# Grouped 3x3 convolution MLP, residual, then non-local attention with batch norm

A Trainium2 kernel in raw Bass, and a series of changes to it. Each change is traced through the code, then its result is given.

The kernel processes sixteen images of 512 channels by 32 by 32 pixels, with one instruction stream per engine and semaphores as the only ordering between them. For each image the PE runs eight slots of grouped 3x3 convolution into a hidden layer and back (`hidden_mid`, `hidden_stacked`, `hidden_outer`, `hidden_ends`, `dx`), and Vector writes the sum of that result, its bias and the image to `x1`. The kernel then projects `x1` to theta, phi and g, forms scores, applies a softmax with its row maximum, and writes the attended, batch-normalised sum back to `x1` for storing. Float32r products are made from high and low parts: Scalar rounds, and Vector or Pool subtracts. `arena` is shared in time by `tp_hi`, `tp_lo`, `pt_hi`, `pt_lo`, `g_hi`, `g_lo` and by the stacked image bands that Pool's DMAs copy for the next image.

## The inputs

The reference program's inputs, by name, type and shape:

~~~text
x: float32 [16, 512, 32, 32]
L0_conv_w1: float32 [32, 64, 144]
L0_conv_b1: float32 [2048]
L0_conv_w2: float32 [32, 16, 64]
L0_conv_b2: float32 [512]
L1_conv_theta_w: float32 [128, 512]
L1_conv_theta_b: float32 [128]
L1_conv_phi_w: float32 [128, 512]
L1_conv_phi_b: float32 [128]
L1_conv_g_w: float32 [128, 512]
L1_conv_g_b: float32 [128]
L1_conv_w_w: float32 [512, 128]
L1_conv_w_b: float32 [512]
L1_conv_bn_gamma: float32 [512]
L1_conv_bn_beta: float32 [512]
L1_conv_bn_mean: float32 [512]
L1_conv_bn_var: float32 [512]
~~~

## The kernel

This version passes the check below.

~~~python
import concourse.bass as bass
from concourse import mybir
from contextlib import ExitStack
F32 = mybir.dt.float32
F32R = mybir.dt.float32r
ALU = mybir.AluOpType
ACT = mybir.ActivationFunctionType
AX = mybir.AxisListType
P = 128
BATCH, CHANNELS, SIDE = 16, 512, 32
PIXELS = SIDE * SIDE
PITCH = SIDE + 2
PADDED = PITCH * PITCH
BLOCKS = CHANNELS // P
HALF = PIXELS // 2
HALF_ROWS = SIDE // 2
HIDDEN, MODEL_CH, WINDOW = 64, 16, 144
MODELS = 32
GROUPS = BLOCKS
PAIRS = 4
SLOTS = 2 * GROUPS
GROUP_CHUNKS = 9
SHIFTS = [(0, 0)] + [(r, c) for r in (-1, 0, 1) for c in (-1, 0, 1) if (r, c) != (0, 0)]
QBLOCKS = PIXELS // P
QUARTER = 2 * P
QUARTERS = PIXELS // QUARTER
ROWS_HELD = 4
ARRIVAL = (1, 3, 0, 2)
BY_VECTOR = 2
BAND = 32
STACK_ROWS = 3 * BAND
BN_EPS = 1e-5
def pair_order(s):
    return (0, 1, 2, 3) if s == 0 else (0, 3, 1, 2)
def conv_attention(nc, x, w1_rows, w2_t, proj_t, ww, per_channel, out):
    with ExitStack() as ctx:
        def sb(name, shape, dt=F32):
            return ctx.enter_context(nc.sbuf_tensor(name, shape, dt))
        def sem(name):
            return ctx.enter_context(nc.semaphore(name))
        xp = sb("xp", [P, BLOCKS, PADDED])
        xp_hi = sb("xp_hi", [P, BLOCKS, PADDED], F32R)
        xp_lo = sb("xp_lo", [P, BLOCKS, PADDED], F32R)
        x1 = sb("x1", [P, BLOCKS, PIXELS])
        x1_hi = sb("x1_hi", [P, BLOCKS, PIXELS], F32R)
        x1_lo = sb("x1_lo", [P, BLOCKS, PIXELS], F32R)
        hidden = sb("hidden", [P, PAIRS, HALF])
        w_first = sb("w_first", [P, GROUPS, PAIRS, HIDDEN])
        w_last = sb("w_last", [P, GROUPS, PAIRS, HIDDEN])
        w_mid_hi = sb("w_mid_hi", [P, GROUPS, PAIRS, P], F32R)
        w_mid_lo = sb("w_mid_lo", [P, GROUPS, PAIRS, P], F32R)
        w2s = sb("w2s", [P, GROUPS * PAIRS, 2 * MODEL_CH])
        wp_hi = sb("wp_hi", [P, 3, BLOCKS, P], F32R)
        wp_lo = sb("wp_lo", [P, 3, BLOCKS, P], F32R)
        ww_hi = sb("ww_hi", [P, CHANNELS], F32R)
        ww_lo = sb("ww_lo", [P, CHANNELS], F32R)
        w_stack = sb("w_stack", [STACK_ROWS, GROUPS, 3, HIDDEN], F32R)
        arena = sb("arena", [P, 10 * PIXELS], F32R)
        probs = sb("probs", [P, 2, PIXELS])
        y_hi = sb("y_hi", [P, QUARTER], F32R)
        y_lo = sb("y_lo", [P, QUARTER], F32R)
        ident = sb("ident", [P, P])
        columns = sb("columns", [P, per_channel.shape[1]])
        b1s, b2s, pbs = columns[:, 0:16], columns[:, 16:20], columns[:, 20:23]
        bn = columns[:, 23:43].rearrange("p (v k) -> p v k", v=5)
        inv = sb("inv", [P, BLOCKS])
        shift = sb("shift", [P, BLOCKS])
        bn_a = sb("bn_a", [P, BLOCKS])
        bn_b = sb("bn_b", [P, BLOCKS])
        neg_max = sb("neg_max", [P, 2])
        row_sum = sb("row_sum", [P, ROWS_HELD])
        row_inv = sb("row_inv", [P, ROWS_HELD])
        held = sb("held", [P, GROUPS + 2])
        def in_arena(at, blocks, cols):
            return arena[:, at * PIXELS:at * PIXELS + blocks * cols].rearrange("p (b c) -> p b c", b=blocks)
        tp_hi, tp_lo = in_arena(0, 2, PIXELS), in_arena(2, 2, PIXELS)
        pt_hi, pt_lo = in_arena(4, QBLOCKS, QUARTER), in_arena(6, QBLOCKS, QUARTER)
        g_hi, g_lo = in_arena(8, QBLOCKS, P), in_arena(9, QBLOCKS, P)
        LOW, HIGH = 0, 1
        def stack_of(grp, band):
            at = (2 * ((grp - 1) % GROUPS) + band) * PADDED
            return arena[0:STACK_ROWS, at:at + PADDED]
        def stack_block(grp):
            return (GROUP_CHUNKS * grp + 2) % BLOCKS
        assert 2 * PADDED <= 4 * PIXELS
        assert 2 * GROUPS * PADDED <= 10 * PIXELS
        hidden_halves = hidden[:, :, :].rearrange("p q n -> p (q n)").rearrange("p (s n) -> p s n", s=2)
        softmax_rows = [probs[:, 0, :], probs[:, 1, :], hidden_halves[:, 0, :], hidden_halves[:, 1, :]]
        g_t = hidden_halves[:, 1, :]
        def stage(n, a):
            whole = isinstance(n, int) and n == 0
            return softmax_rows[a if whole else min(a, 2)]
        mid_raw = x1[:, 0:2, :].rearrange("p k n -> p (k n)").rearrange("p (g q m) -> p g q m", g=GROUPS, q=PAIRS)
        w_stack_raw = x1[0:STACK_ROWS, 0, 0:3 * GROUPS * HIDDEN].rearrange(
            "p (g v d) -> p g v d", g=GROUPS, v=3)
        wp_raw = x1[:, 2:4, :].rearrange("p k n -> p (k n)")[:, 0:3 * BLOCKS * P].rearrange(
            "p (w k o) -> p w k o", w=3, k=BLOCKS)
        ww_raw = x1[:, 3, PIXELS - BLOCKS * P:PIXELS].rearrange("p (k o) -> p k o", k=BLOCKS)
        ps = ctx.enter_context(nc.psum_tensor("ps", [P, 8, HALF], F32))
        BANK_T, BANK_Y, BANK_DX = 4, 6, 7
        def y_bank(j):
            return BANK_Y + j % 2
        def z_bank(j, v):
            return y_bank(j + 1 - v)
        score_banks = [ps[:, 0:2, :], ps[:, 2:4, :]]
        def padded(t, k):
            return t[:, k, :].rearrange("p (h w) -> p h w", w=PITCH)
        padded_all = xp[:, :, :].rearrange("p k (h w) -> p k h w", w=PITCH)
        def shifted_in(image, chunk, half):
            dr, dc = SHIFTS[chunk // BLOCKS]
            r0 = 1 + dr + HALF_ROWS * half
            return image.rearrange("p (h w) -> p h w", w=PITCH)[:, r0:r0 + HALF_ROWS, 1 + dc:1 + dc + SIDE]
        def shifted(t, chunk, half):
            return shifted_in(t[:, chunk % BLOCKS, :], chunk, half)
        def inside(t, k):
            return padded(t, k)[:, 1:1 + SIDE, 1:1 + SIDE]
        w_mid_loaded = sem("w_mid_loaded")
        w_l0_loaded = sem("w_l0_loaded")
        w_stack_loaded = sem("w_stack_loaded")
        w_l1_loaded = sem("w_l1_loaded")
        borders_zero = sem("borders_zero")
        w_mid_zero = sem("w_mid_zero")
        weights_zero = sem("weights_zero")
        ident_zero = sem("ident_zero")
        ident_ready = sem("ident_ready")
        w_mid_rounded = sem("w_mid_rounded")
        w_mid_split = sem("w_mid_split")
        w_stack_zero = sem("w_stack_zero")
        w_stack_rounded = sem("w_stack_rounded")
        w_stack_split = sem("w_stack_split")
        wp_rounded = sem("wp_rounded")
        wp_split = sem("wp_split")
        bn_step = sem("bn_step")
        var_ready = sem("var_ready")
        std_ready = sem("std_ready")
        ww_scaled = sem("ww_scaled")
        ww_transposed = sem("ww_transposed")
        ww_rounded = sem("ww_rounded")
        ww_split = sem("ww_split")
        x_loaded = [sem(f"x_loaded_{a}") for a in range(BLOCKS)]
        xp_copied = sem("xp_copied")
        xp_rounded = sem("xp_rounded")
        xp_split_odd = sem("xp_split_odd")
        xp_split_even = sem("xp_split_even")
        stacked = [sem(f"stacked_{g}") for g in range(GROUPS)]
        hidden_summed = sem("hidden_summed")
        hidden_ready = sem("hidden_ready")
        dx_summed = sem("dx_summed")
        x1_ready = sem("x1_ready")
        x1_rounded = sem("x1_rounded")
        x1_split = sem("x1_split")
        projected = sem("projected")
        proj_biased = sem("proj_biased")
        tp_split = sem("tp_split")
        scored = sem("scored")
        max_found = sem("max_found")
        exp_done = sem("exp_done")
        inv_done = sem("inv_done")
        normalized = sem("normalized")
        transposed = sem("transposed")
        t_rounded = sem("t_rounded")
        t_split = sem("t_split")
        y_summed = sem("y_summed")
        y_rounded = sem("y_rounded")
        y_split = sem("y_split")
        z_summed = sem("z_summed")
        out_added = sem("out_added")
        stored = [sem("stored_0"), sem("stored_1")]
        TH, PH, G = 0, 1, 2
        PROJECTIONS = [(0, TH, 4), (0, PH, 5), (1, PH, 4), (0, G, 5), (1, G, 4), (1, TH, 6)]
        TP_ORDER = [p[:2] for p in PROJECTIONS if p[1] != G]
        def proj_step(half, w):
            return [p[:2] for p in PROJECTIONS].index((half, w))
        T_PER = 2 * (QBLOCKS + 1)
        block = ctx.enter_context(nc.Block())
        @block.sync
        def _(sp):
            def load_x(n, a):
                k = ARRIVAL[a]
                sp.dma_start(stage(n, a), x[n, k * P:(k + 1) * P, :]).then_inc(x_loaded[a], 16)
            def load_first_blocks(n):
                sp.wait_ge(transposed, (n - 1) * T_PER)
                load_x(n, 0)
                load_x(n, 1)
            def store_quarter(n, j):
                sp.wait_ge(out_added, n * 8 + 2 * j + 2)
                sp.dma_start(out[n, :, j * QUARTER:(j + 1) * QUARTER].rearrange("(k p) n -> p k n", p=P),
                             x1[:, :, j * QUARTER:(j + 1) * QUARTER]).then_inc(stored[j // 2], 16)
            def batch(n, has_next, has_second):
                if has_next:
                    sp.wait_ge(dx_summed, n * SLOTS + SLOTS)
                    load_x(n + 1, 2)
                    sp.wait_ge(xp_copied, (n + 1) * BLOCKS + 3)
                    load_x(n + 1, 3)
                for j in range(QUARTERS):
                    store_quarter(n, j)
                if has_second:
                    load_first_blocks(n + 2)
            load_x(0, 0)
            load_x(0, 1)
            rows = w1_rows.rearrange("(g r) d -> r g d", g=GROUPS)
            sp.wait_ge(w_mid_zero, 1)
            for q in range(PAIRS):
                at, cut = 2 * P * q, 32 * q + 16
                sp.dma_start(mid_raw[0:cut, :, q, 0:HIDDEN], rows[at + P:at + P + cut]).then_inc(w_mid_loaded, 16)
                sp.dma_start(mid_raw[cut:P, :, q, HIDDEN:P], rows[at + P + cut:at + 2 * P]).then_inc(w_mid_loaded, 16)
            load_x(0, 2)
            load_x(0, 3)
            sp.wait_ge(weights_zero, 1)
            for q in range(PAIRS):
                at = 2 * P * q
                sp.dma_start(w_first[32 * q:P, :, q, :], rows[at + 32 * q:at + P]).then_inc(w_l0_loaded, 16)
                sp.dma_start(w_last[0:32 * q + 32, :, q, :],
                             rows[at + 2 * P:at + 2 * P + 32 * q + 32]).then_inc(w_l0_loaded, 16)
            for half in range(2):
                sp.dma_start(w2s[half * HIDDEN:(half + 1) * HIDDEN, :, half * MODEL_CH:(half + 1) * MODEL_CH],
                             w2_t[half].rearrange("m d c -> d m c")).then_inc(w_l0_loaded, 16)
            sp.dma_start(columns[:, :], per_channel).then_inc(w_l0_loaded, 16)
            for w in range(3):
                sp.dma_start(wp_raw[:, w, :, :], proj_t[w].rearrange("(k p) o -> p k o", p=P)).then_inc(w_l1_loaded, 16)
            sp.dma_start(ww_raw, ww.rearrange("(k p) o -> p k o", p=P)).then_inc(w_l1_loaded, 16)
            sp.wait_ge(w_stack_zero, 1)
            for part in range(3):
                place = w_stack_raw[part * BAND:(part + 1) * BAND]
                sp.dma_start(place[:, :, 2, :], rows[2 * P:2 * P + BAND]).then_inc(w_stack_loaded, 16)
                sp.dma_start(place[:, :, 0, :], rows[7 * P - BAND:7 * P]).then_inc(w_stack_loaded, 16)
            sp.wait_ge(xp_copied, 2)
            load_x(1, 0)
            load_x(1, 1)
            with sp.Fori(0, BATCH - 2) as n:
                batch(n, True, True)
            batch(BATCH - 2, True, False)
            batch(BATCH - 1, False, False)
            for s in stored:
                sp.wait_ge(s, 16 * 2 * BATCH)
        W_MID_DMAS, W_L0_DMAS, W_L1_DMAS = 2 * PAIRS, 2 * PAIRS + 3, 4
        @block.tensor
        def _(pe):
            mm = nc.tensor.matmul
            def hidden_mid(n, s, q):
                half, grp = divmod(s, GROUPS)
                chunk = GROUP_CHUNKS * grp + 2 * q + 1
                if s > 0:
                    pe.wait_ge(hidden_ready, (n * SLOTS + s - 1) * PAIRS + pair_order(s - 1).index(q) + 1)
                elif q < 2:
                    pe.wait_ge(xp_split_odd, n * BY_VECTOR + q + 1)
                if s == 1 and q == pair_order(0)[0]:
                    pe.wait_ge(xp_split_even, (n + 1) * (BLOCKS - BY_VECTOR))
                mid_hi, mid_lo = w_mid_hi[:, grp, q, :], w_mid_lo[:, grp, q, :]
                for i, (w, image) in enumerate(((mid_hi, xp_hi), (mid_hi, xp_lo), (mid_lo, xp_hi))):
                    mm(ps[:, q, :], w, shifted(image, chunk, half), start=(i == 0), stop=False, skip_group_check=True)
            def hidden_ends(n, s, q):
                half, grp = divmod(s, GROUPS)
                chunk = GROUP_CHUNKS * grp + 2 * q
                if s == 0 and q == 0:
                    pe.wait_ge(xp_copied, (n + 1) * BLOCKS)
                mm(ps[0:HIDDEN, q, :], w_first[:, grp, q, :], shifted(xp, chunk, half), start=False, stop=True,
                   skip_group_check=True)
                mm(ps[HIDDEN:P, q, :], w_last[:, grp, q, :], shifted(xp, chunk + 2, half), start=False, stop=True,
                   skip_group_check=True).then_inc(hidden_summed, 1)
            def hidden_stacked(n, s):
                half, grp = divmod(s, GROUPS)
                if s <= GROUPS:
                    pe.wait_ge(stacked[grp], (n + 1) * 6 * 16)
                w = w_stack[:, grp, :, :].rearrange("p v d -> p (v d)")
                for q, band, chunk, w_cols in ((0, LOW, 2, w[:, HIDDEN:3 * HIDDEN]), (3, HIGH, 6, w[:, 0:2 * HIDDEN])):
                    mm(ps[:, q, :], w_cols, shifted_in(stack_of(grp, band), GROUP_CHUNKS * grp + chunk, half),
                       start=False, stop=False, skip_group_check=True)
            def hidden_outer(n, s):
                half, grp = divmod(s, GROUPS)
                chunk = GROUP_CHUNKS * grp
                mm(ps[0:HIDDEN, 0, :], w_first[:, grp, 0, :], shifted(xp, chunk, half), start=False, stop=True,
                   skip_group_check=True).then_inc(hidden_summed, 1)
                mm(ps[HIDDEN:P, 3, :], w_last[:, grp, 3, :], shifted(xp, chunk + GROUP_CHUNKS - 1, half),
                   start=False, stop=True, skip_group_check=True).then_inc(hidden_summed, 1)
            def dx(n, s):
                pe.wait_ge(hidden_ready, n * SLOTS * PAIRS + (s + 1) * PAIRS)
                if s > 0:
                    pe.wait_ge(x1_ready, n * SLOTS + s)
                elif not (isinstance(n, int) and n == 0):
                    pe.wait_ge(out_added, n * 8)
                for q in range(PAIRS):
                    last = mm(ps[32 * q:32 * q + 32, BANK_DX, :], w2s[:, (s % GROUPS) * PAIRS + q, :],
                              hidden[:, q, :], start=True, stop=True)
                last.then_inc(dx_summed, 1)
            def project(n, half, w):
                step = proj_step(half, w)
                bank = ps[:, PROJECTIONS[step][2], :]
                if step in (0, 2):
                    pe.wait_ge(x1_split, n * SLOTS + GROUPS * (half + 1))
                if 2 <= step < 5:
                    pe.wait_ge(tp_split, n * 4 + step - 1)
                cols = slice(half * HALF, (half + 1) * HALF)
                for k in range(BLOCKS):
                    mm(bank, wp_hi[:, w, k, :], x1_hi[:, k, cols], start=(k == 0), stop=False)
                    mm(bank, wp_hi[:, w, k, :], x1_lo[:, k, cols], start=False, stop=False)
                    last = mm(bank, wp_lo[:, w, k, :], x1_hi[:, k, cols], start=False, stop=(k == BLOCKS - 1))
                last.then_inc(projected, 1)
            def scores(n, i):
                if i == 0:
                    pe.wait_ge(tp_split, n * 4 + 3)
                if i == QBLOCKS // 2:
                    pe.wait_ge(tp_split, n * 4 + 4)
                if i >= 2:
                    pe.wait_ge(exp_done, n * QBLOCKS + i - 1)
                rows = slice(i * P, (i + 1) * P)
                for half in range(2):
                    bank, cols = ps[:, 2 * (i % 2) + half, :], slice(half * HALF, (half + 1) * HALF)
                    mm(bank, tp_hi[:, TH, rows], tp_hi[:, PH, cols], start=True, stop=False)
                    mm(bank, tp_hi[:, TH, rows], tp_lo[:, PH, cols], start=False, stop=False)
                    last = mm(bank, tp_lo[:, TH, rows], tp_hi[:, PH, cols], start=False, stop=True)
                last.then_inc(scored, 1)
            def transpose(n, tau):
                for u in range(2):
                    if tau == 0:
                        src = g_t
                        if u == 0:
                            pe.wait_ge(proj_biased, n * 6 + 5)
                    else:
                        if u == 0:
                            pe.wait_ge(normalized, n * QBLOCKS + tau)
                        pe.wait_ge(t_split, n * T_PER + 2 * (tau - 1) + u + 1)
                        src = softmax_rows[(tau - 1) % ROWS_HELD]
                    for v in range(4):
                        c = (4 * u + v) * P
                        last = nc.tensor.transpose(ps[:, BANK_T + u, v * P:(v + 1) * P], src[:, c:c + P], ident[:, :])
                    last.then_inc(transposed, 1)
            def attend(n, j):
                if j > 0:
                    pe.wait_ge(out_added, n * 8 + 2 * j - 1)
                bank = ps[:, y_bank(j), 0:QUARTER]
                for m in range(QBLOCKS):
                    if m % 4 == 0:
                        pe.wait_ge(t_split, n * T_PER + 2 * (2 * j + 2) + m // 4 + 1)
                    mm(bank, g_hi[:, m, :], pt_hi[:, m, :], start=(m == 0), stop=False)
                    mm(bank, g_hi[:, m, :], pt_lo[:, m, :], start=False, stop=False)
                    last = mm(bank, g_lo[:, m, :], pt_hi[:, m, :], start=False, stop=(m == QBLOCKS - 1))
                last.then_inc(y_summed, 1)
            def output(n, j, v):
                if v == 0:
                    pe.wait_ge(y_rounded, n * QUARTERS + j + 1)
                    if j > 0:
                        pe.wait_ge(out_added, n * 8 + 2 * j)
                places = [ps[:, z_bank(j, v), e * QUARTER:(e + 1) * QUARTER] for e in range(2)]
                for e in range(2):
                    c = slice((2 * v + e) * P, (2 * v + e + 1) * P)
                    mm(places[e], ww_hi[:, c], y_hi[:, :], start=(e == 0), stop=False, skip_group_check=True)
                    mm(places[e], ww_lo[:, c], y_hi[:, :], start=False, stop=False, skip_group_check=True)
                if v == 0:
                    pe.wait_ge(y_split, n * QUARTERS + j + 1)
                for e in range(2):
                    c = slice((2 * v + e) * P, (2 * v + e + 1) * P)
                    last = mm(places[e], ww_hi[:, c], y_lo[:, :], start=False, stop=True, skip_group_check=True)
                last.then_inc(z_summed, 1)
            def image_slot(n, s):
                for q in pair_order(s - 1):
                    hidden_mid(n, s, q)
                hidden_stacked(n, s)
                hidden_outer(n, s)
                dx(n, s - 1)
                hidden_ends(n, s, 1)
                hidden_ends(n, s, 2)
            def batch(n, has_next):
                project(n, 0, TH)
                dx(n, SLOTS - 1)
                project(n, 0, PH)
                project(n, 1, PH)
                project(n, 0, G)
                scores(n, 0)
                project(n, 1, G)
                scores(n, 1)
                transpose(n, 0)
                for i in range(QBLOCKS):
                    j = i // 2
                    if i % 2 == 0:
                        if i + 2 < QBLOCKS:
                            scores(n, i + 2)
                        elif has_next:
                            hidden_mid(n + 1, 0, 0)
                            hidden_mid(n + 1, 0, 1)
                        if j > 0:
                            attend(n, j - 1)
                        transpose(n, i + 1)
                        if i == 0:
                            project(n, 1, TH)
                    else:
                        if j > 0:
                            output(n, j - 1, 0)
                        if i + 2 < QBLOCKS:
                            scores(n, i + 2)
                        elif has_next:
                            hidden_mid(n + 1, 0, 2)
                            hidden_mid(n + 1, 0, 3)
                        transpose(n, i + 1)
                        if j > 0:
                            output(n, j - 1, 1)
                if has_next:
                    hidden_ends(n + 1, 0, 0)
                    hidden_ends(n + 1, 0, 1)
                attend(n, QUARTERS - 1)
                if has_next:
                    hidden_ends(n + 1, 0, 2)
                    hidden_ends(n + 1, 0, 3)
                output(n, QUARTERS - 1, 0)
                output(n, QUARTERS - 1, 1)
                if has_next:
                    for s in range(1, SLOTS):
                        image_slot(n + 1, s)
            pe.wait_ge(w_mid_split, 1)
            for q in range(PAIRS):
                hidden_mid(0, 0, q)
            pe.wait_ge(w_l0_loaded, 16 * W_L0_DMAS)
            for q in range(PAIRS):
                hidden_ends(0, 0, q)
            pe.wait_ge(w_stack_split, 1)
            for s in range(1, GROUPS):
                pe.wait_ge(w_mid_split, s + 1)
                image_slot(0, s)
            pe.wait_ge(ident_ready, 1)
            pe.wait_ge(ww_scaled, BLOCKS)
            for k in range(BLOCKS):
                last = nc.tensor.transpose(ps[:, BANK_Y, k * P:(k + 1) * P], ww_raw[:, k, :], ident[:, :])
            last.then_inc(ww_transposed, 1)
            for s in range(GROUPS, SLOTS):
                image_slot(0, s)
            pe.wait_ge(wp_split, 1)
            pe.wait_ge(ww_split, 1)
            with pe.Fori(0, BATCH - 1) as n:
                batch(n, True)
            batch(BATCH - 1, False)
        @block.scalar
        def _(act):
            activation = nc.scalar.activation
            def relu(n, s, q):
                act.wait_ge(hidden_summed, (n * SLOTS + s) * PAIRS + pair_order(s).index(q) + 1)
                if q == 0 and s > 0:
                    act.wait_ge(dx_summed, n * SLOTS + s)
                grp = s % GROUPS
                activation(hidden[:, q, :], ps[:, q, :], ACT.Relu,
                           bias=b1s[:, grp * PAIRS + q:grp * PAIRS + q + 1]).then_inc(hidden_ready, 1)
            def round_x1(n, s):
                half, grp = divmod(s, GROUPS)
                act.wait_ge(x1_ready, n * SLOTS + s + 1)
                cols = slice(half * HALF, (half + 1) * HALF)
                nc.scalar.copy(x1_hi[:, grp, cols], x1[:, grp, cols]).then_inc(x1_rounded, 1)
            def bias_projection(n, half, w):
                step = proj_step(half, w)
                act.wait_ge(projected, n * 6 + step + 1)
                cols = slice(half * HALF, (half + 1) * HALF)
                if w == G:
                    act.wait_ge(dx_summed, n * SLOTS + SLOTS)
                dst = g_t[:, cols] if w == G else tp_hi[:, w, cols]
                activation(dst, ps[:, PROJECTIONS[step][2], :], ACT.Identity,
                           bias=pbs[:, w:w + 1]).then_inc(proj_biased, 1)
            def exp_rows(n, i):
                act.wait_ge(max_found, n * QBLOCKS + i + 1)
                if i < 3:
                    act.wait_ge(xp_copied, last_x_copied(n, i))
                else:
                    act.wait_ge(transposed, n * T_PER + 2 * (i - ROWS_HELD) + 4)
                e = slice(i % ROWS_HELD, i % ROWS_HELD + 1)
                activation(softmax_rows[i % ROWS_HELD], score_banks[i % 2], ACT.Exp,
                           bias=neg_max[:, i % 2:i % 2 + 1], accum_out=row_sum[:, e]).then_inc(exp_done, 1)
            def last_x_copied(n, i):
                if isinstance(n, int) and n == BATCH - 1:
                    return BATCH * BLOCKS
                return (n + 1) * BLOCKS + (i + 1 if i < 2 else BLOCKS)
            def round_transposed(n, tau):
                for u in range(2):
                    act.wait_ge(transposed, n * T_PER + 2 * tau + u + 1)
                    src = ps[:, BANK_T + u, :].rearrange("p (m n) -> p m n", m=4)
                    if tau == 0:
                        dst = g_hi[:, 4 * u:4 * u + 4, :]
                    else:
                        if u == 0 and tau >= 3 and tau % 2 == 1:
                            act.wait_ge(y_summed, n * QUARTERS + (tau - 1) // 2)
                        c = (tau - 1) % 2 * P
                        dst = pt_hi[:, 4 * u:4 * u + 4, c:c + P]
                    nc.scalar.copy(dst, src).then_inc(t_rounded, 1)
            def round_y(n, j):
                act.wait_ge(y_summed, n * QUARTERS + j + 1)
                if j > 0:
                    act.wait_ge(z_summed, n * 8 + 2 * j)
                nc.scalar.copy(y_hi[:, :], ps[:, y_bank(j), 0:QUARTER]).then_inc(y_rounded, 1)
            def round_image(n, a):
                act.wait_ge(xp_copied, n * BLOCKS + a + 1)
                nc.scalar.copy(xp_hi[:, ARRIVAL[a], :], xp[:, ARRIVAL[a], :]).then_inc(xp_rounded, 1)
            def image_slot(n, s):
                order = pair_order(s)
                relu(n, s, order[0])
                relu(n, s, order[1])
                round_x1(n, s - 1)
                relu(n, s, order[2])
                relu(n, s, order[3])
            def batch(n, has_next):
                bias_projection(n, 0, TH)
                round_x1(n, SLOTS - 1)
                bias_projection(n, 0, PH)
                if has_next:
                    round_image(n + 1, 0)
                bias_projection(n, 1, PH)
                if has_next:
                    round_image(n + 1, 1)
                bias_projection(n, 0, G)
                if has_next:
                    round_image(n + 1, 2)
                bias_projection(n, 1, G)
                exp_rows(n, 0)
                round_transposed(n, 0)
                exp_rows(n, 1)
                exp_rows(n, 2)
                for i in range(QBLOCKS):
                    j = i // 2
                    if i % 2 == 0 and j > 0:
                        if i + 2 < QBLOCKS:
                            exp_rows(n, i + 2)
                        round_y(n, j - 1)
                        round_transposed(n, i + 1)
                    else:
                        round_transposed(n, i + 1)
                        if i == 0:
                            bias_projection(n, 1, TH)
                        if 2 < i + 2 < QBLOCKS:
                            exp_rows(n, i + 2)
                    if i == 6 and has_next:
                        round_image(n + 1, 3)
                if has_next:
                    relu(n + 1, 0, 0)
                    relu(n + 1, 0, 1)
                round_y(n, QUARTERS - 1)
                if has_next:
                    relu(n + 1, 0, 2)
                    relu(n + 1, 0, 3)
                    for s in range(1, SLOTS):
                        image_slot(n + 1, s)
            round_image(0, 0)
            act.wait_ge(w_mid_loaded, 16 * W_MID_DMAS)
            for grp in range(GROUPS):
                nc.scalar.copy(w_mid_hi[:, grp, :, :], mid_raw[:, grp, :, :]).then_inc(w_mid_rounded, 1)
                if grp < BLOCKS - 1:
                    round_image(0, grp + 1)
            act.wait_ge(w_l0_loaded, 16 * W_L0_DMAS)
            for q in range(PAIRS):
                relu(0, 0, q)
            act.wait_ge(w_stack_loaded, 6 * 16)
            nc.scalar.copy(w_stack[:, :, :, :], w_stack_raw).then_inc(w_stack_rounded, 1)
            act.wait_ge(w_l1_loaded, 16 * W_L1_DMAS)
            nc.scalar.copy(wp_hi[:, :, :, :], wp_raw).then_inc(wp_rounded, 1)
            act.wait_ge(var_ready, 1)
            nc.scalar.sqrt(bn_b[:, :], bn_a[:, :]).then_inc(std_ready, 1)
            nc.scalar.preload_act_table(ACT.Exp)
            for s in range(1, GROUPS):
                image_slot(0, s)
            act.wait_ge(ww_transposed, 1)
            nc.scalar.copy(ww_hi[:, :], ps[:, BANK_Y, :]).then_inc(ww_rounded, 1)
            for s in range(GROUPS, SLOTS):
                image_slot(0, s)
            with act.Fori(0, BATCH - 1) as n:
                batch(n, True)
            batch(BATCH - 1, False)
        @block.vector
        def _(dve):
            stt = nc.vector.scalar_tensor_tensor
            def sum_x1(n, s):
                half, grp = divmod(s, GROUPS)
                dve.wait_ge(dx_summed, n * SLOTS + s + 1)
                image = inside(xp, grp)[:, half * HALF_ROWS:(half + 1) * HALF_ROWS, :]
                stt(out=x1[:, grp, half * HALF:(half + 1) * HALF].rearrange("p (h w) -> p h w", w=SIDE),
                    in0=ps[:, BANK_DX, :].rearrange("p (h w) -> p h w", w=SIDE), scalar=b2s[:, grp:grp + 1],
                    in1=image, op0=ALU.add, op1=ALU.add).then_inc(x1_ready, 1)
            def split_x1(n, s):
                half, grp = divmod(s, GROUPS)
                cols = slice(half * HALF, (half + 1) * HALF)
                dve.wait_ge(x1_rounded, n * SLOTS + s + 1)
                nc.vector.tensor_tensor(x1_lo[:, grp, cols], x1[:, grp, cols], x1_hi[:, grp, cols].bitcast(F32),
                                        ALU.subtract).then_inc(x1_split, 1)
            def split_projection(n, half, w):
                step = proj_step(half, w)
                dve.wait_ge(proj_biased, n * 6 + step + 1)
                cols = slice(half * HALF, (half + 1) * HALF)
                stt(out=tp_lo[:, w, cols], in0=ps[:, PROJECTIONS[step][2], :], scalar=pbs[:, w:w + 1],
                    in1=tp_hi[:, w, cols].bitcast(F32), op0=ALU.add, op1=ALU.subtract).then_inc(tp_split, 1)
            def copy_image(n, a):
                dve.wait_ge(x_loaded[a], (n + 1) * 16)
                nc.vector.tensor_copy(inside(xp, ARRIVAL[a]), stage(n, a).rearrange("p (h w) -> p h w", w=SIDE)
                                      ).then_inc(xp_copied, 1)
            def split_image(n, a):
                k = ARRIVAL[a]
                dve.wait_ge(xp_rounded, n * BLOCKS + a + 1)
                nc.vector.tensor_tensor(xp_lo[:, k, :], xp[:, k, :], xp_hi[:, k, :].bitcast(F32),
                                        ALU.subtract).then_inc(xp_split_odd, 1)
            def find_max(n, i):
                dve.wait_ge(scored, n * QBLOCKS + i + 1)
                nc.vector.tensor_reduce(neg_max[:, i % 2:i % 2 + 1], score_banks[i % 2], op=ALU.max, axis=AX.XY,
                                        negate=True).then_inc(max_found, 1)
            def invert_sum(n, i):
                e = slice(i % ROWS_HELD, i % ROWS_HELD + 1)
                dve.wait_ge(exp_done, n * QBLOCKS + i + 1)
                nc.vector.reciprocal(row_inv[:, e], row_sum[:, e]).then_inc(inv_done, 1)
            def split_transposed(n, tau):
                for u in range(2):
                    dve.wait_ge(t_rounded, n * T_PER + 2 * tau + u + 1)
                    src = ps[:, BANK_T + u, :].rearrange("p (m n) -> p m n", m=4)
                    if tau == 0:
                        hi, lo = (t[:, 4 * u:4 * u + 4, :] for t in (g_hi, g_lo))
                    else:
                        c = (tau - 1) % 2 * P
                        hi, lo = (t[:, 4 * u:4 * u + 4, c:c + P] for t in (pt_hi, pt_lo))
                    nc.vector.tensor_tensor(lo, src, hi.bitcast(F32), ALU.subtract).then_inc(t_split, 1)
            def split_y(n, j):
                dve.wait_ge(y_rounded, n * QUARTERS + j + 1)
                nc.vector.tensor_tensor(y_lo[:, :], ps[:, y_bank(j), 0:QUARTER], y_hi[:, :].bitcast(F32),
                                        ALU.subtract).then_inc(y_split, 1)
            def add_out(n, j, v):
                dve.wait_ge(z_summed, n * 8 + 2 * j + v + 1)
                for e in range(2):
                    k = 2 * v + e
                    place = x1[:, k, j * QUARTER:(j + 1) * QUARTER]
                    last = stt(out=place, in0=ps[:, z_bank(j, v), e * QUARTER:(e + 1) * QUARTER],
                               scalar=shift[:, k:k + 1], in1=place, op0=ALU.add, op1=ALU.add)
                last.then_inc(out_added, 1)
            def batch(n, has_next):
                split_projection(n, 0, TH)
                sum_x1(n, SLOTS - 1)
                split_x1(n, SLOTS - 1)
                if has_next:
                    dve.wait_ge(hidden_summed, (n + 1) * SLOTS * PAIRS)
                    copy_image(n + 1, 0)
                split_projection(n, 0, PH)
                if has_next:
                    copy_image(n + 1, 1)
                    split_image(n + 1, 0)
                    copy_image(n + 1, 2)
                split_projection(n, 1, PH)
                if has_next:
                    split_image(n + 1, 1)
                    copy_image(n + 1, 3)
                find_max(n, 0)
                invert_sum(n, 0)
                find_max(n, 1)
                split_transposed(n, 0)
                find_max(n, 2)
                invert_sum(n, 1)
                split_transposed(n, 1)
                split_projection(n, 1, TH)
                for i in range(1, QBLOCKS):
                    j = i // 2
                    if i + 1 < QBLOCKS:
                        invert_sum(n, i + 1)
                    if i % 2 == 1 and j > 0:
                        add_out(n, j - 1, 0)
                    if i + 2 < QBLOCKS:
                        find_max(n, i + 2)
                    if i % 2 == 0 and j > 0:
                        split_y(n, j - 1)
                    split_transposed(n, i + 1)
                    if i % 2 == 1 and j > 0:
                        add_out(n, j - 1, 1)
                split_y(n, QUARTERS - 1)
                add_out(n, QUARTERS - 1, 0)
                add_out(n, QUARTERS - 1, 1)
                if has_next:
                    dve.wait_ge(stored[0], (n + 1) * 32)
                    for s in range(GROUPS):
                        sum_x1(n + 1, s)
                        split_x1(n + 1, s)
                    dve.wait_ge(stored[1], (n + 1) * 32)
                    for s in range(GROUPS, SLOTS - 1):
                        sum_x1(n + 1, s)
                        split_x1(n + 1, s)
            nc.vector.memset(mid_raw, 0.0).then_inc(w_mid_zero, 1)
            dve.wait_ge(borders_zero, 1)
            copy_image(0, 0)
            copy_image(0, 1)
            split_image(0, 0)
            def split_w_mid(grp):
                dve.wait_ge(w_mid_rounded, grp + 1)
                nc.vector.tensor_tensor(w_mid_lo[:, grp, :, :], mid_raw[:, grp, :, :],
                                        w_mid_hi[:, grp, :, :].bitcast(F32), ALU.subtract).then_inc(w_mid_split, 1)
            split_w_mid(0)
            split_image(0, 1)
            copy_image(0, 2)
            copy_image(0, 3)
            split_w_mid(1)
            dve.wait_ge(w_mid_split, 2)
            nc.vector.memset(w_stack_raw, 0.0).then_inc(w_stack_zero, 1)
            for grp in range(2, GROUPS):
                split_w_mid(grp)
            dve.wait_ge(w_stack_rounded, 1)
            middle = slice(BAND, 2 * BAND)
            nc.vector.tensor_tensor(w_stack[middle], w_stack_raw[middle], w_stack[middle].bitcast(F32),
                                    ALU.subtract).then_inc(w_stack_split, 1)
            dve.wait_ge(wp_rounded, 1)
            nc.vector.tensor_tensor(wp_lo[:, :, :, :], wp_raw, wp_hi[:, :, :, :].bitcast(F32),
                                    ALU.subtract).then_inc(wp_split, 1)
            steps = [0]
            def chain(instruction):
                steps[0] += 1
                instruction.then_inc(bn_step, 1)
                dve.wait_ge(bn_step, steps[0])
            WB, GAMMA, BETA, MEAN, VAR = range(5)
            tt, ts = nc.vector.tensor_tensor, nc.vector.tensor_scalar
            dve.wait_ge(w_l0_loaded, 16 * W_L0_DMAS)
            dve.wait_ge(w_l1_loaded, 16 * W_L1_DMAS)
            ts(bn_a[:, :], bn[:, VAR, :], BN_EPS, None, ALU.add).then_inc(var_ready, 1)
            dve.wait_ge(std_ready, 1)
            chain(nc.vector.reciprocal(inv[:, :], bn_b[:, :]))
            chain(tt(bn_b[:, :], inv[:, :], inv[:, :], ALU.mult))
            chain(tt(bn_b[:, :], bn_b[:, :], bn_a[:, :], ALU.mult))
            chain(ts(bn_b[:, :], bn_b[:, :], -0.5, 1.5, ALU.mult, ALU.add))
            chain(tt(inv[:, :], inv[:, :], bn_b[:, :], ALU.mult))
            chain(tt(inv[:, :], inv[:, :], bn[:, GAMMA, :], ALU.mult))
            chain(tt(shift[:, :], bn[:, WB, :], bn[:, MEAN, :], ALU.subtract))
            chain(tt(shift[:, :], shift[:, :], inv[:, :], ALU.mult))
            chain(tt(shift[:, :], shift[:, :], bn[:, BETA, :], ALU.add))
            for k in range(BLOCKS):
                ts(ww_raw[:, k, :], ww_raw[:, k, :], inv[:, k:k + 1], None, ALU.mult).then_inc(ww_scaled, 1)
            for s in range(GROUPS - 1):
                sum_x1(0, s)
                split_x1(0, s)
            dve.wait_ge(ww_rounded, 1)
            tt(ww_lo[:, :], ps[:, BANK_Y, :], ww_hi[:, :].bitcast(F32), ALU.subtract).then_inc(ww_split, 1)
            for s in range(GROUPS - 1, SLOTS - 1):
                sum_x1(0, s)
                split_x1(0, s)
            with dve.Fori(0, BATCH - 1) as n:
                batch(n, True)
            batch(BATCH - 1, False)
        @block.gpsimd
        def _(pool):
            def normalize(n, i):
                pool.wait_ge(inv_done, n * QBLOCKS + i + 1)
                rows, e = softmax_rows[i % ROWS_HELD], slice(i % ROWS_HELD, i % ROWS_HELD + 1)
                nc.gpsimd.tensor_tensor(rows, rows, row_inv[:, e].to_broadcast([P, PIXELS]),
                                        ALU.mult).then_inc(normalized, 1)
            def split_image(n, a):
                k = ARRIVAL[a]
                pool.wait_ge(xp_rounded, n * BLOCKS + a + 1)
                nc.gpsimd.tensor_tensor(xp_lo[:, k, :], xp[:, k, :], xp_hi[:, k, :].bitcast(F32),
                                        ALU.subtract).then_inc(xp_split_even, 1)
            def hold(c):
                nc.gpsimd.tensor_tensor(held[:, c:c + 1], ident[:, 0:1], ident[:, 0:1], ALU.mult)
            def stack(n, grp):
                k = stack_block(grp)
                a = ARRIVAL.index(k)
                if a < BY_VECTOR:
                    pool.wait_ge(xp_split_odd, n * BY_VECTOR + a + 1)
                else:
                    pool.wait_ge(xp_split_even, n * (BLOCKS - BY_VECTOR) + a - BY_VECTOR + 1)
                hold(grp)
                for band, rows in enumerate((slice(0, BAND), slice(P - BAND, P))):
                    for part, image in enumerate((xp_hi, xp_hi, xp_lo)):
                        pool.dma_start(stack_of(grp, band)[part * BAND:(part + 1) * BAND, :],
                                       image[rows, k, :]).then_inc(stacked[grp], 16)
            def batch(n, has_next):
                if has_next:
                    split_image(n + 1, 2)
                normalize(n, 0)
                for i in range(1, QBLOCKS):
                    normalize(n, i)
                if has_next:
                    pool.wait_ge(scored, (n + 1) * QBLOCKS)
                    hold(GROUPS)
                    stack(n + 1, 1)
                    split_image(n + 1, 3)
                    pool.wait_ge(y_summed, (n + 1) * QUARTERS)
                    hold(GROUPS + 1)
                    for grp in (2, 3, 0):
                        stack(n + 1, grp)
            for edge in (padded_all[:, :, 0:PITCH:PITCH - 1, :], padded_all[:, :, 1:1 + SIDE, 0:PITCH:PITCH - 1]):
                last = nc.gpsimd.memset(edge, 0.0)
            last.then_inc(borders_zero, 1)
            nc.gpsimd.memset(w_first[:, :, :, :], 0.0)
            nc.gpsimd.memset(w_last[:, :, :, :], 0.0)
            nc.gpsimd.memset(w2s[:, :, :], 0.0).then_inc(weights_zero, 1)
            nc.gpsimd.memset(ident[:, :], 0.0).then_inc(ident_zero, 1)
            pool.wait_ge(ident_zero, 1)
            nc.gpsimd.affine_select(out=ident[:, :], in_=ident[:, :], compare_op=ALU.not_equal, fill=1.0, base=0,
                                    pattern=[[-1, P]], channel_multiplier=1).then_inc(ident_ready, 1)
            split_image(0, 2)
            split_image(0, 3)
            pool.wait_ge(ident_ready, 1)
            for grp in (1, 2, 3, 0):
                stack(0, grp)
            with pool.Fori(0, BATCH - 1) as n:
                batch(n, True)
            batch(BATCH - 1, False)
def kernel(x, L0_conv_w1, L0_conv_b1, L0_conv_w2, L0_conv_b2, L1_conv_theta_w, L1_conv_theta_b, L1_conv_phi_w,
           L1_conv_phi_b, L1_conv_g_w, L1_conv_g_b, L1_conv_w_w, L1_conv_w_b, L1_conv_bn_gamma, L1_conv_bn_beta,
           L1_conv_bn_mean, L1_conv_bn_var):
    import numpy as np
    import concourse.bacc as bacc
    from concourse.bass_utils import run_bass_kernel_spmd
    x = np.asarray(x)
    arrays = {
        "x": x.reshape(BATCH, CHANNELS, PIXELS),
        "w1_rows": np.asarray(L0_conv_w1).transpose(0, 2, 1).reshape(MODELS * WINDOW, HIDDEN),
        "w2_t": np.asarray(L0_conv_w2).transpose(0, 2, 1).reshape(MODELS // 2, 2, HIDDEN, MODEL_CH).transpose(1, 0, 2, 3),
        "proj_t": np.stack([np.asarray(w).T for w in (L1_conv_theta_w, L1_conv_phi_w, L1_conv_g_w)]),
        "ww": np.asarray(L1_conv_w_w),
        "per_channel": np.concatenate([np.asarray(v).reshape(-1, P) for v in (
            L0_conv_b1, L0_conv_b2, L1_conv_theta_b, L1_conv_phi_b, L1_conv_g_b, L1_conv_w_b, L1_conv_bn_gamma,
            L1_conv_bn_beta, L1_conv_bn_mean, L1_conv_bn_var)]).T,
    }
    arrays = {name: np.ascontiguousarray(a) for name, a in arrays.items()}
    nc = bacc.Bacc("TRN2", target_bir_lowering=False, num_devices=1)
    aps = {name: nc.dram_tensor(f"in_{name}", a.shape, mybir.dt.from_np(a.dtype), kind="ExternalInput").ap()
           for name, a in arrays.items()}
    out = nc.dram_tensor("out", (BATCH, CHANNELS, PIXELS), F32, kind="ExternalOutput").ap()
    conv_attention(nc, out=out, **aps)
    r = run_bass_kernel_spmd(nc, [{f"in_{name}": a for name, a in arrays.items()}], core_ids=[0])
    return r.results[0]["out"].reshape(x.shape)
~~~

## The check

Each version is built for the chip and then run in the instruction-level simulator with its race detector on. The run must end, and the outputs must be finite and agree with the reference within bounds. A version can fail by a data race (a PSUM bank conflict among them), a semaphore race, a deadlock, NaN or inf, wrong values, a read of memory that it has not written, or a refusal by the build. The simulator fills memory that was never written with NaN and refuses most reads of bytes that still belong to an earlier tile.

## Change 1, to the kernel above

~~~diff
--- before.py
+++ after.py
@@ -70,7 +70,7 @@
         neg_max = sb("neg_max", [P, 2])
         row_sum = sb("row_sum", [P, ROWS_HELD])
         row_inv = sb("row_inv", [P, ROWS_HELD])
-        held = sb("held", [P, GROUPS + 2])
+        held = sb("held", [P, 1])
         def in_arena(at, blocks, cols):
             return arena[:, at * PIXELS:at * PIXELS + blocks * cols].rearrange("p (b c) -> p b c", b=blocks)
         tp_hi, tp_lo = in_arena(0, 2, PIXELS), in_arena(2, 2, PIXELS)
@@ -738,8 +738,8 @@
                 pool.wait_ge(xp_rounded, n * BLOCKS + a + 1)
                 nc.gpsimd.tensor_tensor(xp_lo[:, k, :], xp[:, k, :], xp_hi[:, k, :].bitcast(F32),
                                         ALU.subtract).then_inc(xp_split_even, 1)
-            def hold(c):
-                nc.gpsimd.tensor_tensor(held[:, c:c + 1], ident[:, 0:1], ident[:, 0:1], ALU.mult)
+            def hold():
+                nc.gpsimd.tensor_tensor(held[:, :], ident[:, 0:1], ident[:, 0:1], ALU.mult)
             def stack(n, grp):
                 k = stack_block(grp)
                 a = ARRIVAL.index(k)
@@ -747,7 +747,7 @@
                     pool.wait_ge(xp_split_odd, n * BY_VECTOR + a + 1)
                 else:
                     pool.wait_ge(xp_split_even, n * (BLOCKS - BY_VECTOR) + a - BY_VECTOR + 1)
-                hold(grp)
+                hold()
                 for band, rows in enumerate((slice(0, BAND), slice(P - BAND, P))):
                     for part, image in enumerate((xp_hi, xp_hi, xp_lo)):
                         pool.dma_start(stack_of(grp, band)[part * BAND:(part + 1) * BAND, :],
@@ -760,11 +760,11 @@
                     normalize(n, i)
                 if has_next:
                     pool.wait_ge(scored, (n + 1) * QBLOCKS)
-                    hold(GROUPS)
+                    hold()
                     stack(n + 1, 1)
                     split_image(n + 1, 3)
                     pool.wait_ge(y_summed, (n + 1) * QUARTERS)
-                    hold(GROUPS + 1)
+                    hold()
                     for grp in (2, 3, 0):
                         stack(n + 1, grp)
             for edge in (padded_all[:, :, 0:PITCH:PITCH - 1, :], padded_all[:, :, 1:1 + SIDE, 0:PITCH:PITCH - 1]):
~~~

The change shrinks `held` from `GROUPS + 2` columns to one and makes every `hold()` write that column instead of a column of its own. Two things are to be checked: whether successive Pool writes to `held` are ordered without a semaphore wait on each other, and whether each `hold()` still stands between the waits and the DMAs of `stack` as it did.

Before the loop, Pool calls `stack(0, 1)` and then `stack(0, 2)`. Group 1 has block 3, arrival 1, so its `hold()` follows a wait for `xp_split_odd` at 2. Group 2 has block 0, arrival 2, so its `hold()` follows a wait for `xp_split_even` at 1. That count comes from Pool's own `split_image(0, 2)`, issued before the first `hold()`, so reaching it says nothing about that `hold()`.

The `tensor_tensor` in `hold()` carries no `then_inc`, and the DMAs between the two calls raise `stacked[1]`, which the PE awaits. The Trainium skill's "GPSIMD Engine Reference" says consecutive Pool instructions are no barrier between Q7 cores, and by the detector's rule queue position is no edge between these two writes either. Both calls now write the single column of `held`, and the second write is unordered against the first: a data race. On a chip each core would store the same product of `ident` twice in its own partitions, so only the detector's rule is broken.

In `stack`, the wait, `hold()` and the `dma_start` calls keep their printed order, so the second place stands.

Verdict: it fails with a data race.

Result: the version failed with a data race.

~~~text
RaceCondition: Single-core race (core 0)
WRITE(held) without proper synchronization with prior op WRITE(held) which is Pool instruction #15, but this WRITE is only synchronized with Pool instructions through #13.
Prior Instruction I-2743 :  PL TensorTensor wait:S[xp_split_odd]>=2 out=[dt.float32@held_set:[[1, 128], [1, 1]]] in=[dt.float32@ident_set:[[128, 128], [1, 1]], dt.float32@ident_set:[[128, 128], [1, 1]]] op=AluOpType.mult 
Current Instruction I-2751 :  PL TensorTensor wait:S[xp_split_even]>=1 out=[dt.float32@held_set:[[1, 128], [1, 1]]] in=[dt.float32@ident_set:[[128, 128], [1, 1]], dt.float32@ident_set:[[128, 128], [1, 1]]] op=AluOpType.mult 
~~~

## Change 2, to the kernel above

~~~diff
--- before.py
+++ after.py
@@ -70,19 +70,23 @@
         neg_max = sb("neg_max", [P, 2])
         row_sum = sb("row_sum", [P, ROWS_HELD])
         row_inv = sb("row_inv", [P, ROWS_HELD])
-        held = sb("held", [P, GROUPS + 2])
+        held = sb("held", [P, 1])
         def in_arena(at, blocks, cols):
             return arena[:, at * PIXELS:at * PIXELS + blocks * cols].rearrange("p (b c) -> p b c", b=blocks)
         tp_hi, tp_lo = in_arena(0, 2, PIXELS), in_arena(2, 2, PIXELS)
         pt_hi, pt_lo = in_arena(4, QBLOCKS, QUARTER), in_arena(6, QBLOCKS, QUARTER)
         g_hi, g_lo = in_arena(8, QBLOCKS, P), in_arena(9, QBLOCKS, P)
+        BANDS = (slice(0, BAND), slice(P - BAND, P))
         LOW, HIGH = 0, 1
+        def stack_index(grp, band):
+            return 2 * ((grp - 1) % GROUPS) + band
         def stack_of(grp, band):
-            at = (2 * ((grp - 1) % GROUPS) + band) * PADDED
+            at = stack_index(grp, band) * PADDED
             return arena[0:STACK_ROWS, at:at + PADDED]
         def stack_block(grp):
             return (GROUP_CHUNKS * grp + 2) % BLOCKS
-        assert 2 * PADDED <= 4 * PIXELS
+        STACKS_IN_TP = 3
+        assert STACKS_IN_TP * PADDED <= 4 * PIXELS
         assert 2 * GROUPS * PADDED <= 10 * PIXELS
         hidden_halves = hidden[:, :, :].rearrange("p q n -> p (q n)").rearrange("p (s n) -> p s n", s=2)
         softmax_rows = [probs[:, 0, :], probs[:, 1, :], hidden_halves[:, 0, :], hidden_halves[:, 1, :]]
@@ -738,20 +742,23 @@
                 pool.wait_ge(xp_rounded, n * BLOCKS + a + 1)
                 nc.gpsimd.tensor_tensor(xp_lo[:, k, :], xp[:, k, :], xp_hi[:, k, :].bitcast(F32),
                                         ALU.subtract).then_inc(xp_split_even, 1)
-            def hold(c):
-                nc.gpsimd.tensor_tensor(held[:, c:c + 1], ident[:, 0:1], ident[:, 0:1], ALU.mult)
-            def stack(n, grp):
-                k = stack_block(grp)
-                a = ARRIVAL.index(k)
-                if a < BY_VECTOR:
-                    pool.wait_ge(xp_split_odd, n * BY_VECTOR + a + 1)
-                else:
-                    pool.wait_ge(xp_split_even, n * (BLOCKS - BY_VECTOR) + a - BY_VECTOR + 1)
-                hold(grp)
-                for band, rows in enumerate((slice(0, BAND), slice(P - BAND, P))):
-                    for part, image in enumerate((xp_hi, xp_hi, xp_lo)):
-                        pool.dma_start(stack_of(grp, band)[part * BAND:(part + 1) * BAND, :],
-                                       image[rows, k, :]).then_inc(stacked[grp], 16)
+            def hold():
+                nc.gpsimd.tensor_tensor(held[:, :], ident[:, 0:1], ident[:, 0:1], ALU.mult)
+            def stack(n, first, last):
+                for grp in (1, 2, 3, 0):
+                    for band in (LOW, HIGH):
+                        if not first <= stack_index(grp, band) < last:
+                            continue
+                        k = stack_block(grp)
+                        a = ARRIVAL.index(k)
+                        if a < BY_VECTOR:
+                            pool.wait_ge(xp_split_odd, n * BY_VECTOR + a + 1)
+                        else:
+                            pool.wait_ge(xp_split_even, n * (BLOCKS - BY_VECTOR) + a - BY_VECTOR + 1)
+                        hold()
+                        for part, image in enumerate((xp_hi, xp_hi, xp_lo)):
+                            pool.dma_start(stack_of(grp, band)[part * BAND:(part + 1) * BAND, :],
+                                           image[BANDS[band], k, :]).then_inc(stacked[grp], 16)
             def batch(n, has_next):
                 if has_next:
                     split_image(n + 1, 2)
@@ -760,13 +767,12 @@
                     normalize(n, i)
                 if has_next:
                     pool.wait_ge(scored, (n + 1) * QBLOCKS)
-                    hold(GROUPS)
-                    stack(n + 1, 1)
+                    hold()
+                    stack(n + 1, 0, STACKS_IN_TP)
                     split_image(n + 1, 3)
                     pool.wait_ge(y_summed, (n + 1) * QUARTERS)
-                    hold(GROUPS + 1)
-                    for grp in (2, 3, 0):
-                        stack(n + 1, grp)
+                    hold()
+                    stack(n + 1, STACKS_IN_TP, 2 * GROUPS)
             for edge in (padded_all[:, :, 0:PITCH:PITCH - 1, :], padded_all[:, :, 1:1 + SIDE, 0:PITCH:PITCH - 1]):
                 last = nc.gpsimd.memset(edge, 0.0)
             last.then_inc(borders_zero, 1)
@@ -779,9 +785,7 @@
                                     pattern=[[-1, P]], channel_multiplier=1).then_inc(ident_ready, 1)
             split_image(0, 2)
             split_image(0, 3)
-            pool.wait_ge(ident_ready, 1)
-            for grp in (1, 2, 3, 0):
-                stack(0, grp)
+            stack(0, 0, 2 * GROUPS)
             with pool.Fori(0, BATCH - 1) as n:
                 batch(n, True)
             batch(BATCH - 1, False)
~~~

The change reduces `held` to one column, issues the stacks by index so that three precede the `y_summed` wait, and drops the `ident_ready` wait ahead of the first stacks. Two things are to be checked: whether the reads of `ident` and writes of `held` in `hold()` are ordered after the earlier Pool accesses, and whether the third stack overwrites only `arena` bytes already dead once `scored` is reached.

Pool's `affine_select` writes all of `ident` and increments `ident_ready`. Pool then issues both `split_image` calls, which wait for `xp_rounded` at 3 and 4, and enters `stack(0, 0, 2 * GROUPS)`. Its first pass is group 1, band `LOW`: block 3, arrival 1, a wait for `xp_split_odd` at 2, then `hold()` reads `ident[:, 0:1]`.

`xp_rounded` comes from Scalar copies and `xp_split_odd` from Vector subtractions; their chain back to Pool ends at `borders_zero`. Pool's wait on `ident_zero` covers the memset of `ident`, not the later `affine_select`. With the `ident_ready` wait deleted, the read in the first `hold()` races with the `affine_select` write. A second fault follows: band `HIGH` repeats the same satisfied wait and rewrites `held`. It needs a second `hold()`, so it is met later. On a chip the core owning a partition makes both `ident` accesses, and the product is scratch; the detector's rule is what breaks.

Stack index 2 fills `arena` columns 2312 to 3467, inside `tp_hi` and `tp_lo` (0 to 4095), last read by `scores(n, 7)`, so `scored` covers it.

Verdict: it fails with a data race.

Result: the version failed with a data race.

~~~text
RaceCondition: Single-core race (core 0)
READ(ident) without proper synchronization with prior op WRITE(ident) which is Pool instruction #12, but this READ is only synchronized with Pool instructions through #10.
Prior Instruction I-2734 :  PL TensorScalarAffineSelect out=[dt.float32@ident_set:[[128, 128], [1, 128]]] in=[R[Pool_val_1065353216_2735], dt.float32@ident_set:[[128, 128], [1, 128]]] base=0 pattern=[[-1, 128]] channel_multiplier=1 compare_op=AluOpType.not_equal fill_value=nan  update:S[ident_ready]++1
Current Instruction I-2742 :  PL TensorTensor wait:S[xp_split_odd]>=2 out=[dt.float32@held_set:[[1, 128], [1, 1]]] in=[dt.float32@ident_set:[[128, 128], [1, 1]], dt.float32@ident_set:[[128, 128], [1, 1]]] op=AluOpType.mult 
~~~

## Change 3, to the kernel above

~~~diff
--- before.py
+++ after.py
@@ -70,19 +70,22 @@
         neg_max = sb("neg_max", [P, 2])
         row_sum = sb("row_sum", [P, ROWS_HELD])
         row_inv = sb("row_inv", [P, ROWS_HELD])
-        held = sb("held", [P, GROUPS + 2])
         def in_arena(at, blocks, cols):
             return arena[:, at * PIXELS:at * PIXELS + blocks * cols].rearrange("p (b c) -> p b c", b=blocks)
         tp_hi, tp_lo = in_arena(0, 2, PIXELS), in_arena(2, 2, PIXELS)
         pt_hi, pt_lo = in_arena(4, QBLOCKS, QUARTER), in_arena(6, QBLOCKS, QUARTER)
         g_hi, g_lo = in_arena(8, QBLOCKS, P), in_arena(9, QBLOCKS, P)
+        BANDS = (slice(0, BAND), slice(P - BAND, P))
         LOW, HIGH = 0, 1
+        def stack_index(grp, band):
+            return 2 * ((grp - 1) % GROUPS) + band
         def stack_of(grp, band):
-            at = (2 * ((grp - 1) % GROUPS) + band) * PADDED
+            at = stack_index(grp, band) * PADDED
             return arena[0:STACK_ROWS, at:at + PADDED]
         def stack_block(grp):
             return (GROUP_CHUNKS * grp + 2) % BLOCKS
-        assert 2 * PADDED <= 4 * PIXELS
+        STACKS_IN_TP = 3
+        assert STACKS_IN_TP * PADDED <= 4 * PIXELS
         assert 2 * GROUPS * PADDED <= 10 * PIXELS
         hidden_halves = hidden[:, :, :].rearrange("p q n -> p (q n)").rearrange("p (s n) -> p s n", s=2)
         softmax_rows = [probs[:, 0, :], probs[:, 1, :], hidden_halves[:, 0, :], hidden_halves[:, 1, :]]
@@ -738,20 +741,20 @@
                 pool.wait_ge(xp_rounded, n * BLOCKS + a + 1)
                 nc.gpsimd.tensor_tensor(xp_lo[:, k, :], xp[:, k, :], xp_hi[:, k, :].bitcast(F32),
                                         ALU.subtract).then_inc(xp_split_even, 1)
-            def hold(c):
-                nc.gpsimd.tensor_tensor(held[:, c:c + 1], ident[:, 0:1], ident[:, 0:1], ALU.mult)
-            def stack(n, grp):
-                k = stack_block(grp)
-                a = ARRIVAL.index(k)
-                if a < BY_VECTOR:
-                    pool.wait_ge(xp_split_odd, n * BY_VECTOR + a + 1)
-                else:
-                    pool.wait_ge(xp_split_even, n * (BLOCKS - BY_VECTOR) + a - BY_VECTOR + 1)
-                hold(grp)
-                for band, rows in enumerate((slice(0, BAND), slice(P - BAND, P))):
-                    for part, image in enumerate((xp_hi, xp_hi, xp_lo)):
-                        pool.dma_start(stack_of(grp, band)[part * BAND:(part + 1) * BAND, :],
-                                       image[rows, k, :]).then_inc(stacked[grp], 16)
+            def stack(n, first, last):
+                for grp in (1, 2, 3, 0):
+                    for band in (LOW, HIGH):
+                        if not first <= stack_index(grp, band) < last:
+                            continue
+                        k = stack_block(grp)
+                        a = ARRIVAL.index(k)
+                        if a < BY_VECTOR:
+                            pool.wait_ge(xp_split_odd, n * BY_VECTOR + a + 1)
+                        else:
+                            pool.wait_ge(xp_split_even, n * (BLOCKS - BY_VECTOR) + a - BY_VECTOR + 1)
+                        for part, image in enumerate((xp_hi, xp_hi, xp_lo)):
+                            pool.dma_start(stack_of(grp, band)[part * BAND:(part + 1) * BAND, :],
+                                           image[BANDS[band], k, :]).then_inc(stacked[grp], 16)
             def batch(n, has_next):
                 if has_next:
                     split_image(n + 1, 2)
@@ -760,13 +763,10 @@
                     normalize(n, i)
                 if has_next:
                     pool.wait_ge(scored, (n + 1) * QBLOCKS)
-                    hold(GROUPS)
-                    stack(n + 1, 1)
+                    stack(n + 1, 0, STACKS_IN_TP)
                     split_image(n + 1, 3)
                     pool.wait_ge(y_summed, (n + 1) * QUARTERS)
-                    hold(GROUPS + 1)
-                    for grp in (2, 3, 0):
-                        stack(n + 1, grp)
+                    stack(n + 1, STACKS_IN_TP, 2 * GROUPS)
             for edge in (padded_all[:, :, 0:PITCH:PITCH - 1, :], padded_all[:, :, 1:1 + SIDE, 0:PITCH:PITCH - 1]):
                 last = nc.gpsimd.memset(edge, 0.0)
             last.then_inc(borders_zero, 1)
@@ -779,9 +779,7 @@
                                     pattern=[[-1, P]], channel_multiplier=1).then_inc(ident_ready, 1)
             split_image(0, 2)
             split_image(0, 3)
-            pool.wait_ge(ident_ready, 1)
-            for grp in (1, 2, 3, 0):
-                stack(0, grp)
+            stack(0, 0, 2 * GROUPS)
             with pool.Fori(0, BATCH - 1) as n:
                 batch(n, True)
             batch(BATCH - 1, False)
~~~

The change removes `held`, `hold` and the `ident_ready` wait before the first stacks, and issues stacks by index, three of them before the `y_summed` wait. Two things are to be checked: whether every DMA in `stack` is held back by the semaphore waits printed before it, and whether the third stack lies in `tp_hi` and `tp_lo` bytes whose last reads `scored` covers.

Each (group, band) pass of `stack` waits before its three DMAs. Group 1 uses block 3 and `xp_split_odd` at 2n+2; group 2, block 0 and `xp_split_even` at 2n+1; group 3, block 1 and `xp_split_odd` at 2n+1; group 0, block 2 and `xp_split_even` at 2n+2. Each counted subtraction writes `xp_lo` and runs after the `xp_rounded` of its `xp_hi`, so one count covers both sources. The Trainium skill's "DMA: Bandwidth & Descriptors" places the wait on the issuing sequencer before dispatch, so no compute instruction is needed between. The DMAs touch neither `ident` nor `held`, and the PE keeps `pe.wait_ge(ident_ready, 1)`. Two bands of three DMAs give 96, matching `(n + 1) * 6 * 16`.

Stack index 2 covers columns 2312 to 3467; `tp_hi` and `tp_lo` cover 0 to 4095. `scores` reads them after `tp_split`, and `scored` at 8(n+1) follows `scores(n, 7)`, the last reader. Index 2 is group 2, whose split `split_image(n + 1, 2)` opens the batch, so its wait cannot deadlock. Indices 3 to 7 follow `y_summed` at 4(n+1), after the last `attend`.

Verdict: it passes the check.

Result: the version passed the check.

## Change 4, on top of change 3

~~~diff
--- before.py
+++ after.py
@@ -70,6 +70,7 @@
         neg_max = sb("neg_max", [P, 2])
         row_sum = sb("row_sum", [P, ROWS_HELD])
         row_inv = sb("row_inv", [P, ROWS_HELD])
+        held = sb("held", [P, GROUPS + 2])
         def in_arena(at, blocks, cols):
             return arena[:, at * PIXELS:at * PIXELS + blocks * cols].rearrange("p (b c) -> p b c", b=blocks)
         tp_hi, tp_lo = in_arena(0, 2, PIXELS), in_arena(2, 2, PIXELS)
@@ -685,7 +686,6 @@
             copy_image(0, 2)
             copy_image(0, 3)
             split_w_mid(1)
-            dve.wait_ge(w_mid_split, 2)
             nc.vector.memset(w_stack_raw, 0.0).then_inc(w_stack_zero, 1)
             for grp in range(2, GROUPS):
                 split_w_mid(grp)
~~~

The change declares a `held` buffer again and removes the Vector wait on `w_mid_split` ahead of the memset of `w_stack_raw`. Two things are to be checked: whether that memset is ordered after the reads of `mid_raw` in `split_w_mid(0)` and `split_w_mid(1)`, and whether `w_stack_zero` alone orders the loads into `w_stack_raw` after those same reads.

`mid_raw` is `x1` blocks 0 and 1, 512 columns per group: group 0 holds columns 0 to 511 and group 1 holds 512 to 1023. `w_stack_raw` is columns 0 to 767 on partitions 0 to 95 of block 0. `split_w_mid(0)` and `split_w_mid(1)` read those columns, and the Vector memset then writes the first 768 of them on those partitions. The Scalar reads are covered, because Vector waits for `w_mid_rounded` at 2.

Vector's own reads are not. After `split_w_mid(0)`, Vector waits for `xp_rounded` at 2, `x_loaded[2]`, `x_loaded[3]` and `w_mid_rounded` at 2. The first leads back to `copy_image(0, 1)`, which precedes `split_w_mid(0)`; the others come from Sync loads and Scalar copies that do not wait on `w_mid_split`. Without that wait, issue order alone separates the read of `x1` in `split_w_mid(0)` from the memset's write, a write-after-read race. `split_w_mid(1)` is exposed likewise, over columns 512 to 767.

`sp.wait_ge(w_stack_zero, 1)` is met by the memset's own increment, so the loads follow the memset; the open edge lies ahead of it. The redeclared `held` feeds no instruction.

Verdict: it fails with a data race.

Result: the version failed with a data race.

~~~text
RaceCondition: Single-core race (core 0)
WRITE(x1) without proper synchronization with prior op READ(x1) which is DVE instruction #5, but this WRITE is only synchronized with DVE instructions through #3.
Prior Instruction I-2268 : DVE TensorTensor wait:S[w_mid_rounded]>=1 out=[dt.float32r@w_mid_lo_set:[[2048, 128], [1, 512]]] in=[dt.float32@x1_set:[[4096, 128], [1, 512]], dt.float32@w_mid_hi_set:[[2048, 128], [1, 512]]] op=AluOpType.subtract  update:S[w_mid_split]++1
Current Instruction I-2277 : DVE Memset out=[dt.float32@x1_set:[[4096, 96], [1, 768]]] mode=Const constant=0  update:S[w_stack_zero]++1
~~~
